# Rescheduling the second-half modulation matmuls, the MLP gate's PSUM placement and the Exp table load around the start of the attention pipeline

A Trainium2 kernel in raw Bass, reviewed for correctness before it was run.

## The reference

~~~python
import numpy as np
import jax
import jax.numpy as jnp
def _softmax(x, axis=-1):
    return jax.nn.softmax(x, axis=axis)
def _gelu(x):
    return jax.nn.gelu(x, approximate=True)
def _silu(x):
    return jax.nn.silu(x)
def _sigmoid(x):
    return jax.nn.sigmoid(x)
def _layernorm(x, axis=-1, eps=1e-05):
    m = jnp.mean(x, axis=axis, keepdims=True)
    v = jnp.var(x, axis=axis, keepdims=True)
    return (x - m) / jnp.sqrt(v + eps)
def _scatter_add(tgt, idx, src, axis=0):
    return tgt.at[idx].add(src)
def _segment_sum(src, seg, n):
    return jax.ops.segment_sum(src, seg, n)
kernel_name = 'mk_adaln_d1_jaxref_r8_71baa8'
def setup_inputs(seed: int=0):
    np.random.seed(seed)
    _w = jnp.asarray
    def _L0_attn_setup():
        import jax, jax.numpy as jnp
        import numpy as np
        HIDDEN = 256
        KEY = 256
        EPS = 1e-05
        key = jax.random.key(seed)
        k1, k2, k3 = jax.random.split(key, 3)
        B, S = (4, 256)
        x = jax.random.normal(k1, (B, S, HIDDEN), dtype=jnp.float32)
        bq = 1.0 / np.sqrt(HIDDEN)
        qkv = jax.random.uniform(k2, (HIDDEN, KEY * 3), minval=-bq, maxval=bq, dtype=jnp.float32)
        bo = 1.0 / np.sqrt(KEY)
        o_proj = jax.random.uniform(k3, (KEY, HIDDEN), minval=-bo, maxval=bo, dtype=jnp.float32)
        gamma = jnp.ones((HIDDEN,), dtype=jnp.float32)
        beta = jnp.zeros((HIDDEN,), dtype=jnp.float32)
        return {'x': x, 'qkv': qkv, 'o_proj': o_proj, 'gamma': gamma, 'beta': beta}
    _L0_attn_in = _L0_attn_setup()
    def _L0_ffn_setup():
        import jax, jax.numpy as jnp
        import numpy as np
        TOP_K = 4
        key = jax.random.key(seed)
        ks = jax.random.split(key, 8)
        B, S, D, E, H, HS = (2, 256, 256, 16, 128, 512)
        scaled = lambda k, shape, fan: jax.random.normal(k, shape, jnp.float32) * fan ** (-0.5)
        return {'x': jax.random.normal(ks[0], (B, S, D), jnp.float32), 'w_router': scaled(ks[1], (D, E), D), 'we1': scaled(ks[2], (E, D, H), D), 'we3': scaled(ks[3], (E, D, H), D), 'we2': scaled(ks[4], (E, H, D), H), 'ws1': scaled(ks[5], (D, HS), D), 'ws3': scaled(ks[6], (D, HS), D), 'ws2': scaled(ks[7], (HS, D), HS)}
    _L0_ffn_in = _L0_ffn_setup()
    _L0_c = _w((lambda *s: np.random.randn(*s).astype(np.float32) * 0.05)(2, 256))
    _L0_wmod = _w((lambda *s: np.random.randn(*s).astype(np.float32) * 0.05)(256, 6 * 256) * 256 ** (-0.5))
    _d = {'L0_attn_x': _L0_attn_in['x'], 'L0_attn_qkv': _L0_attn_in['qkv'], 'L0_attn_o_proj': _L0_attn_in['o_proj'], 'L0_attn_gamma': _L0_attn_in['gamma'], 'L0_attn_beta': _L0_attn_in['beta'], 'L0_ffn_w_router': _L0_ffn_in['w_router'], 'L0_ffn_we1': _L0_ffn_in['we1'], 'L0_ffn_we3': _L0_ffn_in['we3'], 'L0_ffn_we2': _L0_ffn_in['we2'], 'L0_ffn_ws1': _L0_ffn_in['ws1'], 'L0_ffn_ws3': _L0_ffn_in['ws3'], 'L0_ffn_ws2': _L0_ffn_in['ws2'], 'L0_c': _L0_c, 'L0_wmod': _L0_wmod}
    _x0 = _d['L0_attn_x']
    _d['L0_attn_x'] = jax.random.normal(jax.random.fold_in(jax.random.key(seed), 1), (2, 1024, 256), dtype=_x0.dtype)
    del _x0
    return _d
def reference(L0_attn_x, L0_attn_qkv, L0_attn_o_proj, L0_attn_gamma, L0_attn_beta, L0_ffn_w_router, L0_ffn_we1, L0_ffn_we3, L0_ffn_we2, L0_ffn_ws1, L0_ffn_ws3, L0_ffn_ws2, L0_c, L0_wmod):
    def _L0_attn_ref(x, qkv, o_proj, gamma, beta):
        import jax, jax.numpy as jnp
        import numpy as np
        HIDDEN = 256
        KEY = 256
        EPS = 1e-05
        residual = x
        mu = jnp.mean(x, axis=-1, keepdims=True)
        var = jnp.mean((x - mu) ** 2, axis=-1, keepdims=True)
        x_norm = (x - mu) / jnp.sqrt(var + EPS) * gamma + beta
        q = x_norm @ qkv[:, :KEY]
        k = x_norm @ qkv[:, KEY:2 * KEY]
        v = x_norm @ qkv[:, 2 * KEY:]
        scale = 1.0 / jnp.sqrt(jnp.float32(KEY))
        scores = jnp.einsum('bsk,btk->bst', q, k) * scale
        S_len = x.shape[1]
        causal = jnp.tril(jnp.ones((S_len, S_len), dtype=bool))
        scores = jnp.where(causal[None], scores, -jnp.inf)
        attn = jax.nn.softmax(scores, axis=-1)
        out = attn @ v
        out = out @ o_proj
        return out + residual
    def _L0_ffn_ref(x, w_router, we1, we3, we2, ws1, ws3, ws2):
        import jax, jax.numpy as jnp
        import numpy as np
        TOP_K = 4
        B, S, D = x.shape
        T = B * S
        E = w_router.shape[1]
        xt = x.reshape(T, D)
        probs = jax.nn.softmax(xt @ w_router, axis=-1)
        top_w, top_i = jax.lax.top_k(probs, TOP_K)
        top_w = top_w / jnp.sum(top_w, axis=-1, keepdims=True)
        cw = jnp.zeros((T, E), xt.dtype).at[jnp.arange(T)[:, None], top_i].add(top_w)
        g = jax.nn.silu(jnp.einsum('td,edh->teh', xt, we1)) * jnp.einsum('td,edh->teh', xt, we3)
        g = g * cw[:, :, None]
        moe_out = jnp.einsum('teh,ehd->td', g, we2)
        shared = jax.nn.silu(xt @ ws1) * (xt @ ws3) @ ws2
        k = TOP_K
        out = shared / (k + 1) + moe_out * (k / (k + 1))
        return out.reshape(B, S, D)
    x = L0_attn_x
    mod = (_silu(L0_c) @ L0_wmod).reshape(L0_c.shape[0], 6, 1, -1)
    sa, ca, ga, sb, cb, gb = (mod[:, 0], mod[:, 1], mod[:, 2], mod[:, 3], mod[:, 4], mod[:, 5])
    ga = (2 * (ga >= 0) - 1) * jnp.maximum(jnp.abs(ga), 0.25)
    gb = (2 * (gb >= 0) - 1) * jnp.maximum(jnp.abs(gb), 0.25)
    h = _layernorm(x, axis=-1) * (1 + ca) + sa
    x = x + ga * _L0_attn_ref(h, L0_attn_qkv, L0_attn_o_proj, L0_attn_gamma, L0_attn_beta)
    h = _layernorm(x, axis=-1) * (1 + cb) + sb
    x = x + gb * _L0_ffn_ref(h, L0_ffn_w_router, L0_ffn_we1, L0_ffn_we3, L0_ffn_we2, L0_ffn_ws1, L0_ffn_ws3, L0_ffn_ws2)
    return x
_drawn_inputs = setup_inputs
def setup_inputs(seed=0):
    import zlib
    import numpy as np
    out = dict(_drawn_inputs(seed))
    spreads = {'L0_attn_gamma': (1.0, 0.6), 'L0_attn_beta': (0.0, 0.8)}
    factors = {'L0_attn_qkv': 5.127,
     'L0_attn_o_proj': 5.288,
     'L0_ffn_w_router': 3.585,
     'L0_ffn_we1': 3.366,
     'L0_ffn_we3': 3.273,
     'L0_ffn_we2': 3.227,
     'L0_ffn_ws1': 7.321,
     'L0_ffn_ws3': 6.899,
     'L0_ffn_ws2': 6.845}
    for name, (base, spread) in spreads.items():
        noise = np.random.default_rng([zlib.crc32(name.encode()), seed]).standard_normal(out[name].shape)
        drawn = base * np.exp(spread * noise) if base else spread * noise
        out[name] = jnp.asarray(drawn.astype(out[name].dtype))
    for name, factor in factors.items():
        out[name] = (out[name] * factor).astype(out[name].dtype)
    return out
~~~

## The kernel before

This version passed the check below.

Parts that the change does not touch are left out, as marked.

~~~python
from contextlib import ExitStack
import concourse.bass as bass
from concourse import mybir
F32 = mybir.dt.float32
F32R = mybir.dt.float32r
I32 = mybir.dt.int32
U32 = mybir.dt.uint32
ALU = mybir.AluOpType
ACT = mybir.ActivationFunctionType
AX = mybir.AxisListType
PE_ENGINE, SP_ENGINE = mybir.EngineType.PE, mybir.EngineType.SP
P = 128
D = 256
DC = D // P
B, S = 2, 1024
T = B * S
NT = S // P
TILES = B * NT
E = 16
TOPK = 4
H = 128
HS = 512
SH = HS // H
EX = SH + E
TB = 512
NB = T // TB
BT = TB // P
EPS = 1e-5
BANK = 512
MASKED = -1e30
GATE_FLOOR = 0.25
WX = 3 * D
# ... lines 33 to 37 left out
FIRST = -5
LAST = TILES
KEY_SLOTS = NT + 2
ROW = D + 2 * E
CAP = T
XG_ROWS = E * CAP + P
NTL = (T * TOPK - E) // P + E + 1
NPAIR = NTL // 2
UNITS_SH = NB * SH
RING = 4
Y_ROWS = T * (TOPK + 1) + 2 * RING * P
LOADS = ((0, 4), (7, 12), (4, 7), (12, 16))
LOAD_OF = {e: n for n, (first, end) in enumerate(LOADS) for e in range(first, end)}
# ... lines 51 to 56 left out
OWN = 8
RINGED = NPAIR - OWN
def own_loads():
    return sum(len(tiles_of(n)) for n in range(RINGED, NPAIR))
OWN_BEHIND = {5 + 3 * m: RINGED + m for m in range(OWN)}
TAIL = 3
# ... lines 63 to 76 left out
UNITS = BT + 2 * (NT - BT)
PT_RING = 3
# ... lines 79 to 81 left out
NG = TILES // BT
SENDS = {9: 4, 10: 4, 11: 4, 12: 4, 13: 4, 14: 4, 15: 4, 16: 4}
RANKED_AT = (7, 11, 15)
RESIDUAL_BY_VECTOR = 12
# ... lines 86 to 92 left out
POWERS = {}
# ... lines 94 to 99 left out
UNITS_FIRST = 12
def adaln_block(nc, x, qkv, o_proj, gamma, beta, w_router, we1, we3, we2, ws1, ws3, ws2, c_in, wmod, out):
    xg = nc.dram_tensor("xg_rows", (XG_ROWS, ROW), F32, kind="Internal").ap()
    yb = nc.dram_tensor("y_rows", (Y_ROWS, D), F32, kind="Internal").ap()
    ctx = ExitStack()
    with ctx:
        def sem(name):
            return ctx.enter_context(nc.semaphore(name))
        ORIGIN = (nc.sbuf_base + 31) // 32 * 32
        A, Bq, C, X1, HR = 0, 15360, 32768, 40960, 45056
        MISC = 49664
# ... lines 111 to 135 left out
        SCR = A + 13824
# ... lines 137 to 174 left out
        mod_cols = sb("mod_cols", [P, B, 2, DC])
        gate_b = sb("gate_b", [P, B, D])
        ident = sb("ident", [P, P])
        ident_r = sb("ident_r", [P, P], F32R)
        MARKS = free[0]
# ... lines 180 to 230 left out
        KS = KEY_SLOTS * P
        V_HI, Q_HI, V_LO, Q_LO = 0, KEY_SLOTS * D, KEY_SLOTS * D + 2 * D, 2 * KEY_SLOTS * D + 2 * D
# ... lines 233 to 248 left out
        ps = ctx.enter_context(nc.psum_tensor("ps", [P, 8, BANK], F32))
        X0, Y0, Y1, TR = 4, 6, 7, 6
        def score_banks(t):
            return ps[:, 2 * (t % 2):2 * (t % 2) + 2, :].rearrange("p b n -> p (b n)")[:, 0:(t % NT + 1) * P]
# ... lines 253 to 256 left out
        LG_AT, RANK_AT, COUNT_AT = D, D + 4 * E, D + 8 * E
# ... lines 258 to 266 left out
        s_const, s_ones, s_siluc, s_silub, s_gt, s_wt_mm, s_wt_a, s_wt_d = (sem(n) for n in (
            "const", "ones", "siluc", "silub", "gate_chain", "wT_mm", "wT_act", "wT_dve"))
        s_mod1_mm, s_ga_mm, s_cols_mm, s_gb_mm = (sem(n) for n in (
            "mod1_mm", "gate_a_mm", "mod_cols_mm", "gate_b_mm"))
        s_mod1, s_ga_raw, s_ga, s_cols, s_gb_raw = (sem(n) for n in (
            "mod1", "gate_a_raw", "gate_a", "mod_cols", "gate_b_raw"))
        s_gb = sem("gate_b")
        s_table, s_eps = sem("act_table"), sem("eps")
        s_constr, s_wqk_mm, s_wvo_mm, s_wvo_raw, s_wvf = (sem(n) for n in (
# ... lines 276 to 324 left out
        def _(sp):
# ... lines 326 to 351 left out
            sp.wait_ge(s_cols_mm, 1)
            sp.wait_ge(s_gb_mm, B)
            sp.wait_ge(s_wvo_mm, 1)
            for c in range(DC):
# ... lines 356 to 432 left out
        def _(pool):
# ... lines 434 to 464 left out
            READ_BY = {1: "h", 2: "xn", 3: "z2"}
# ... lines 466 to 518 left out
                    router_constants()
                send(SENDS.get(s, 0))
            done(pool, "scores", TILES - 1)
            nc.gpsimd.iota(first_of[:, 0, :].rearrange("p (r n) -> p r n", r=RING),
                           pattern=[[2, RING], [2 * RING, NPAIR // RING]], base=0, channel_multiplier=0,
                           allow_small_or_imprecise_dtypes=True).then_inc(s_mark_const, 1)
            for r in range(RING):
                nc.gpsimd.memset(sent_all[:, :, r:r + 1], 16.0 * loads_of(NPAIR - RING + r)).then_inc(s_mark_const, 1)
            send(TILES * TOPK - sent[0])
            for n in range(NPAIR):
                r = n % RING
                pool.wait_ge(s_ry, n + 1)
                for i in tiles_of(n):
                    nc.gpsimd.indirect_dma_start(
                        out=yb, out_offset=bass.IndirectOffsetOnAxis(ap=dest[:, 2 * n + i:2 * n + i + 1].bitcast(U32), axis=0),
                        in_=y_sb[:, r, i, :], in_offset=None).then_inc(s_back[r], 16)
        @block.scalar
        def _(act):
            def load_modulation(n):
                act.dma_start(wmod_sb[:, :, 2 * n * D:2 * (n + 1) * D],
                              wmod[:, 2 * n * D:2 * (n + 1) * D].rearrange("(c p) n -> p c n", p=P)
                              ).then_inc(s_ld_wmod[n], 16)
            tables = [0]
            def load_table(func):
                act.wait_ge(s_eps, 1)
                if tables[0]:
                    act.wait_ge(s_table, tables[0])
                nc.scalar.activation(table_out[:], eps[:], func).then_inc(s_table, 1)
                tables[0] += 1
            load_modulation(0)
            load_table(ACT.Silu)
            act.wait_ge(s_ld_c, 16)
            nc.scalar.activation(silu_c[:], cols[:, 2:4, :], ACT.Silu).then_inc(s_siluc, 1)
            act.dma_start(o_sb[:], o_proj.rearrange("(c p) n -> p c n", p=P)).then_inc(s_ld_o, 16)
            load_modulation(1)
            load_modulation(2)
            act.wait_ge(s_const, 5)
            nc.scalar.activation(ident_r[:], ident[:], ACT.Copy).then_inc(s_constr, 1)
            nc.scalar.activation(mask_r[:], mask_raw[:], ACT.Copy).then_inc(s_constr, 1)
            act.wait_ge(s_wt_mm, 1)
            nc.scalar.activation(wT_sb[:, 0, :, :], ps[:, 6, :].rearrange("p (k c) -> p k c", k=DC), ACT.Copy
                                 ).then_inc(s_wt_a, 1)
            act.wait_ge(s_wt_mm, 3)
            nc.scalar.activation(wT_sb[:, 2, :, :], ps[:, 5, :].rearrange("p (k c) -> p k c", k=DC), ACT.Copy
                                 ).then_inc(s_wt_a, 1)
            act.wait_ge(s_wqk_mm, 1)
            nc.scalar.activation(wqk_hi, ps[:, 6, :].rearrange("p (c d) -> p c d", c=DC), ACT.Copy,
                                 scale=D ** -0.5).then_inc(s_wqk_hi, 1)
            def wvo_copy():
                act.wait_ge(s_wvo_mm, 1)
                nc.scalar.activation(wT_sb[:, 2, :, :], ps[:, 7, :].rearrange("p (c d) -> p c d", c=DC), ACT.Copy
                                     ).then_inc(s_wvo_raw, 1)
            def wvo_split(b):
                act.wait_ge(s_wvf, b + 1)
                nc.scalar.activation(wvo_hi[:, b, :, :], wT_sb[:, b, :, :], ACT.Copy).then_inc(s_wvo_hi, 1)
            def gate_a_copy():
                act.wait_ge(s_ga_mm, 2)
                nc.scalar.activation(mod_a[:, 1, 2 * D:3 * D], ps[:, 3, 0:D], ACT.Copy).then_inc(s_ga_raw, 1)
            def gate_b_copy():
                act.wait_ge(s_gb_mm, 2)
                nc.scalar.activation(gate_b[:], ps[:, 5, :].rearrange("p (b d) -> p b d", b=B), ACT.Copy
                                     ).then_inc(s_gb_raw, 1)
            def split_shared(e):
                act.wait_ge(s_ld_s, 5 * 16)
                act.wait_ge(s_wvo_lo, B)
                nc.scalar.activation(w_hi_s[:, e, 0:W2], w_raw_s[:, e, 0:W2], ACT.Copy).then_inc(s_whi_s, 1)
            def split_routed(e):
                act.wait_ge(s_ld_w[LOAD_OF[e]], 5 * 16)
                done(act, "pv", TILES - 1)
                nc.scalar.activation(w_hi_r[:, e, :], w_raw_r[:, e, :], ACT.Copy).then_inc(s_whi_r, 1)
            def silu_step(n):
                bank, whole = unit(n)
                act.wait_ge(s_ab, n + 1)
                if n < 2:
                    done(act, "vq", TILES - 1)
                elif n != UNITS_FIRST:
                    act.wait_ge(s_y, before_unit(n) + 1)
                if n == UNITS_FIRST + 1:
                    act.wait_ge(s_shared, UNITS_FIRST // SH)
                nc.scalar.activation(whole, ps[:, bank, :], ACT.Silu).then_inc(s_silu, 1)
            def router_exp(g):
                act.wait_ge(s_shifted, g + 1)
                nc.scalar.activation(cw[:], cw[:], ACT.Exp).then_inc(s_rexp, 1)
            def norm2(t):
                j = place_of(3, t)
                done(act, "shift3", t)
                if t == TILES - 1:
                    act.wait_ge(s_regions, 16 * 5)
                nc.scalar.activation(hrow[:, t, 0:D], x1[:, t, :], ACT.Identity, scale=rstd[:, 2, j:j + 1],
                                     bias=shift[:, 2, t % 4:t % 4 + 1]).then_inc(tl["z2"], 1)
            def norm2_cols(t):
                done(act, "h2T", t)
                done(act, "hlo", t - 2)
                if t == 0:
                    act.wait_ge(s_cols, 1)
                for c in range(DC):
                    last = nc.scalar.activation(h2f[:, t % 2, c, :], ps[:, Y0, c * P:(c + 1) * P], ACT.Identity,
                                                scale=mod_cols[:, t // NT, 1, c:c + 1],
                                                bias=mod_cols[:, t // NT, 0, c:c + 1])
                last.then_inc(tl["h2f"], 1)
            def norm2_hi(t):
                b, j = divmod(t, BT)
                done(act, "h2f", t)
                nc.scalar.activation(h2T_hi[:, b, :, j * P:(j + 1) * P], h2f[:, t % 2, :, :], ACT.Copy
                                     ).then_inc(tl["hhi"], 1)
            def norm2_rows(t):
                done(act, "h2T", t + 1)
                nc.scalar.activation(hrow[:, t, 0:D], ps[:, Y0, D:2 * D], ACT.Copy).then_inc(tl["h2row"], 1)
            def norm1_rows(t):
                done(act, "shift2", t)
                done(act, "xT", t - 2)
                nc.scalar.activation(xn[:, t % 2, :], h[:, t % 2, :], ACT.Identity,
                                     scale=rstd[:, 1, place_of(2, t):place_of(2, t) + 1], bias=shift[:, 1, t % 4:t % 4 + 1]
                                     ).then_inc(tl["xn"], 1)
            for s in range(FIRST, LAST + 1):
                if s == -2:
                    wvo_copy()
                if s == 1:
                    gate_b_copy()
                if 0 <= s - 4:
                    norm2_cols(s - 4)
                if s == LAST:
                    norm2(s - 3)
                    norm2_rows(s - 5)
                t = s - 1
                if 0 <= t < TILES:
                    for u, first, n in units_of(t):
                        done(act, "pT", u)
                        if u >= PT_RING:
                            done(act, "pv", tile_of_unit(u - PT_RING))
                        nc.scalar.activation(pT_hi[:, u % PT_RING, 0:n * P], ps[:, X0 + u % 2, 0:n * P],
                                             ACT.Copy).then_inc(tl["pthi"], 1)
                if s == LAST:
                    router_exp(NG - 2)
                    load_table(ACT.Silu)
                    silu_step(0)
                if 0 <= s - 5 and s < LAST:
                    norm2_rows(s - 5)
                if 0 <= s - 3 and s < LAST:
                    norm2(s - 3)
                if 0 <= s - 4:
                    norm2_hi(s - 4)
                t = s + 2
                if 0 <= t < TILES:
                    at = slot_of(t) * P
                    done(act, "xT", t)
                    if t == 0:
                        act.wait_ge(s_ld_cols, 32)
                    done(act, "xlo", t - 2)
                    for c in range(DC):
                        last = nc.scalar.activation(xf[:, t % 2, c, :], ps[:, Y0, c * P:(c + 1) * P], ACT.Identity,
                                                    scale=cols[:, 0, c:c + 1], bias=cols[:, 1, c:c + 1])
                    last.then_inc(tl["xf"], 1)
                    done(act, "xf", t)
                    if t >= KEY_SLOTS:
                        done(act, "scores", NT - 1)
                    nc.scalar.activation(xnT_hi[:, :, at:at + P], xf[:, t % 2, :, :], ACT.Copy
                                         ).then_inc(tl["xhi"], 1)
                t = s
                if 0 <= t < TILES:
                    done(act, "negmax", t)
                    if t >= 2:
                        done(act, "pT", units_of(t - 2)[-1][0])
                    done(act, "rinv", t - 4)
                    nc.scalar.activation(probs[:, t % 2, 0:(t % NT + 1) * P], score_banks(t), ACT.Exp,
                                         bias=negmax[:, t % 4:t % 4 + 1],
                                         accum_out=rowsum[:, t % 4:t % 4 + 1]).then_inc(tl["exp"], 1)
                t = s + 1
                if 0 <= t < TILES:
                    done(act, "vq", t)
                    done(act, "scores", t - 2)
                    if t >= KEY_SLOTS:
                        done(act, "pv", NT - 1)
                    nc.scalar.activation(vq(V_HI, Q_HI, t), ps[:, Y1, :].rearrange("p (two x) -> p two x", two=2),
                                         ACT.Copy).then_inc(tl["vqhi"], 1)
                if s == -1:
                    gate_a_copy()
                if 0 <= s + 3 < TILES:
                    norm1_rows(s + 3)
                if s == -2:
                    wvo_split(0)
                    load_table(ACT.Exp)
                if s == 5:
                    wvo_split(1)
                if s - 1 in RANKED_AT and s < LAST:
                    router_exp(RANKED_AT.index(s - 1))
                if 12 <= s < 12 + SH:
                    split_shared(s - 12)
            norm2(TILES - 2)
            norm2_cols(TILES - 3)
            norm2_rows(TILES - 4)
            silu_step(1)
            norm2(TILES - 1)
            norm2_cols(TILES - 2)
            norm2_rows(TILES - 3)
            norm2_hi(TILES - 3)
            norm2_hi(TILES - 2)
            splits = {3: [0, 1], 4: [2, 3], 5: [4, 5], 6: [6, 7], 7: [8, 9], 8: [10, 11], 9: [12], 10: [13, 14], 11: [15]}
            for n in range(2, UNITS_FIRST):
                silu_step(n)
                if n == 2:
                    norm2_cols(TILES - 1)
                    norm2_rows(TILES - 2)
                    norm2_hi(TILES - 1)
                if n == 3:
                    norm2_rows(TILES - 1)
                if n == 2:
                    router_exp(NG - 1)
                    load_table(ACT.Silu)
                for e in splits.get(n, []):
                    split_routed(e)
            def x_hi(n):
                act.wait_ge(s_rxT, n + 1)
                nc.scalar.activation(xT_hi[:, n % 2].rearrange("p i c t -> p (i c t)"), ps[:, 6 + n % 2, :], ACT.Copy
                                     ).then_inc(s_rxhi, 1)
            def g_rows_hi(n):
                act.wait_ge(s_rgT, n + 1)
                nc.scalar.activation(gT_hi[:, n % 2].rearrange("p i t -> p (i t)"), ps[:, 2 + n % 2, 0:2 * P],
                                     ACT.Copy).then_inc(s_rghi, 1)
            def silu_rows(n):
                act.wait_ge(s_rgu, n + 1)
                nc.scalar.activation(r_silu[:, n % 2], ps[:, n % 2, :].rearrange("p (i w) -> p i w", i=2)[:, :, 0:H],
                                     ACT.Silu).then_inc(s_rsilu, 1)
            def y_rows(n):
                r = n % RING
                act.wait_ge(s_rdown, n + 1)
                if n >= RING:
                    act.wait_ge(s_back[r], 16 * loads_of(n - RING))
                nc.scalar.activation(y_sb[:, r].rearrange("p i d -> p (i d)"), ps[:, 4 + n % 2, :], ACT.Copy
                                     ).then_inc(s_ry, 1)
            silu_step(UNITS_FIRST)
# ... lines 750 to 764 left out
        def _(dve):
# ... lines 766 to 822 left out
            def wvo_split(b):
                dve.wait_ge(s_wvo_hi, b + 1)
                nc.vector.tensor_tensor(wvo_lo[:, b, :, :], wT_sb[:, b, :, :], wvo_hi[:, b, :, :].bitcast(F32),
                                        ALU.subtract).then_inc(s_wvo_lo, 1)
            def modulation2():
                dve.wait_ge(s_cols_mm, 1)
                for half in range(2):
# ... lines 830 to 833 left out
            def gate_b_chain():
                dve.wait_ge(s_gb_raw, 1)
                dve.wait_ge(s_ga, 2)
                gate(gate_b[:], gate_b[:], gate_tmp[:]).then_inc(s_gb, 1)
            def stats(n, src, t):
                done(dve, f"stat{n}", t - 4)
# ... lines 840 to 1027 left out
            def shared_out(b):
                dve.wait_ge(s_y, SH * (b + 1))
                gate_ = gate_b[:, b * TB // S:b * TB // S + 1, :].broadcast_to((P, BT // 2, D))
                if b == 0:
                    dve.wait_ge(s_gb, 1)
# ... lines 1033 to 1054 left out
            def gate_of(b, n):
                return gate_b[:, b * TB // S:b * TB // S + 1, :].broadcast_to((P, n, D))
            def scale(b):
                y = whole(b)[0]
# ... lines 1059 to 1139 left out
            stats_end(2, 3, "shift2")
            modulation2()
            for s in range(0, LAST + 1):
                t = s - 1
                if 0 <= t < TILES:
                    for u, first, n in units_of(t):
                        done(dve, "pthi", u)
                        nc.vector.tensor_tensor(pT_lo[:, u % PT_RING, 0:n * P], ps[:, X0 + u % 2, 0:n * P],
                                                pT_hi[:, u % PT_RING, 0:n * P].bitcast(F32), ALU.subtract
                                                ).then_inc(tl["ptlo"], 1)
# ... lines 1150 to 1306 left out
        def _(pe):
            def split3(dst, w, x_, first, last):
                nc.tensor.matmul(dst, w[0], x_[0], start=first, stop=False)
                nc.tensor.matmul(dst, w[0], x_[1], start=False, stop=False)
                return nc.tensor.matmul(dst, w[1], x_[0], start=False, stop=last)
            def modulation(dst, n0, n1, b):
                for c in range(DC):
                    last = nc.tensor.matmul(dst, silu_b[:, b, c, :], wmod_sb[:, c, n0:n1], start=(c == 0),
                                            stop=(c == DC - 1))
                return last
            def turning():
                pe.wait_ge(s_const, 4)
                for _ in range(9):
                    nc.tensor.matmul(ps[:, X0, 0:P], ident[:], ident[:], start=True, stop=True)
            turning()
            pe.wait_ge(s_silub, 2)
            pe.wait_ge(s_ld_wmod[0], 16)
            modulation(ps[:, 0, :], 0, 2 * D, 0).then_inc(s_mod1_mm, 1)
            pe.wait_ge(s_const, 5)
            pe.wait_ge(s_ld_qkv, 16)
# ... lines 1327 to 1331 left out
                last.then_inc(s_wt_mm, 1)
            pe.wait_ge(s_wt_a, 1)
            pe.wait_ge(s_wt_d, 1)
            for c in range(DC):
                for k in range(DC):
                    last = nc.tensor.matmul(ps[:, 6, c * D:(c + 1) * D], wT_sb[:, 0, k, c * P:(c + 1) * P],
                                            wT_sb[:, 1, k, :], start=(k == 0), stop=(k == DC - 1))
            last.then_inc(s_wqk_mm, 1)
            pe.wait_ge(s_ld_wmod[1], 16)
            modulation(ps[:, 2, 0:D], 2 * D, 3 * D, 0).then_inc(s_ga_mm, 1)
            pe.wait_ge(s_wt_a, 2)
            pe.wait_ge(s_ld_o, 16)
            for c in range(DC):
                for k in range(DC):
                    last = nc.tensor.matmul(ps[:, 7, c * D:(c + 1) * D], wT_sb[:, 2, k, c * P:(c + 1) * P],
                                            o_sb[:, k, :], start=(k == 0), stop=(k == DC - 1))
            last.then_inc(s_wvo_mm, 1)
            def modulation1():
                pe.wait_ge(s_silub, 4)
                modulation(ps[:, 1, :], 0, 2 * D, 1).then_inc(s_mod1_mm, 1)
            def gate_a():
                modulation(ps[:, 3, 0:D], 2 * D, 3 * D, 1).then_inc(s_ga_mm, 1)
            def modulation2():
                pe.wait_ge(s_ld_wmod[2], 16)
                for half in range(2):
                    for m in range(DC):
                        n0 = (3 + half) * D + m * P
                        for c in range(DC):
                            last = nc.tensor.matmul(ps[:, 4, (half * DC + m) * B:(half * DC + m + 1) * B],
                                                    wmod_sb[:, c, n0:n0 + P], silu_c[:, :, c],
                                                    start=(c == 0), stop=(c == DC - 1))
                last.then_inc(s_cols_mm, 1)
            def gate_b(b):
                modulation(ps[:, 5, b * D:(b + 1) * D], 5 * D, 6 * D, b).then_inc(s_gb_mm, 1)
            def transpose_back(t):
                if t < TILES:
                    done(pe, "z2", t)
                    done(pe, "xf", min(t + 5, TILES - 1))
                done(pe, "h2f", t - 1)
                done(pe, "h2row", t - 2)
                if t < TILES:
                    for c in range(DC):
                        last = nc.tensor.transpose(ps[:, Y0, c * P:(c + 1) * P], hrow[:, t, c * P:(c + 1) * P],
                                                   ident[:])
                if t > 0:
                    for c in range(DC):
                        last = nc.tensor.transpose(ps[:, Y0, D + c * P:D + (c + 1) * P], h2f[:, (t - 1) % 2, c, :],
                                                   ident[:])
                last.then_inc(tl["h2T"], 1)
            def logits(t, to):
                done(pe, "h2f", t)
                if t == 0:
                    pe.wait_ge(s_ld_wr, 16)
                for c in range(DC):
                    last = nc.tensor.matmul(to, h2f[:, t % 2, c, :], wr[:, c, :], start=(c == 0), stop=(c == DC - 1))
                return last
            def rank(g, to):
                pe.wait_ge(s_chosen, g + 1)
                pe.wait_ge(s_ones2, 11)
                if g > 0:
                    pe.wait_ge(s_carry, g)
                by_tile = to.rearrange("p (t e) -> p t e", e=E)
                nc.tensor.matmul(to, earlier[:], chosen[:].rearrange("p t e -> p (t e)"), start=True, stop=False)
                for t in range(BT - 1):
                    nc.tensor.matmul(by_tile[:, t + 1:, :], ones[:],
                                     chosen[:, t:t + 1, :].broadcast_to((P, BT - 1 - t, E)), start=False, stop=False,
                                     skip_group_check=True)
# ... lines 1399 to 1415 left out
                    done(pe, "exp", TILES - 1)
                first = unit(n)[0]
                for bank, to in ((first, w1_at), (first + 1, w3_at)):
                    if n == 0 and to is w3_at:
                        done(pe, "x1", TILES - 2)
                    for c in range(DC):
                        cols_ = slice(to(c), to(c) + H)
                        last = split3(ps[:, bank, :], (w_hi_s[:, e, cols_], w_lo_s[:, e, cols_]),
                                      (h2T_hi[:, b, c, :], h2T_lo[:, b, c, :]), c == 0, c == DC - 1)
                last.then_inc(s_ab, 1)
            def down(n, tiles=range(BT)):
                b, e = divmod(n, SH)
                pe.wait_ge(s_g, n + 1)
                for j in tiles:
                    if e == 0 and 0 < b < NB - 1 and j % 2 == 0:
                        pe.wait_ge(s_gated, 2 * (b - 1) + j // 2 + 1)
                    to = ps[:, 4 + j // 2, j % 2 * D:(j % 2 + 1) * D]
                    tok = slice(j * P, (j + 1) * P)
                    last = nc.tensor.matmul(to, unit(n)[1][:, tok], w_raw_s[:, e, W2:WX],
                                            start=(e == 0 and b < NB - 1 and j % 2 == 0), stop=(e == SH - 1),
                                            skip_group_check=True)
                if BT - 1 in tiles or n == UNITS_SH - 1:
                    last.then_inc(s_y, 1)
            def place_sum(k, first):
                pe.wait_ge(s_yin[max(k, 1) - 1][NB - 1], 32 if k < 2 else 16)
                for j in range(BT):
                    nc.tensor.matmul(ps[:, 4 + j // 2, j % 2 * D:(j % 2 + 1) * D], ident[:],
                                     y_in[k][:, (NB - 1) * BT + j, :], start=(first and j % 2 == 0), stop=False,
                                     skip_group_check=True)
            for s in range(FIRST, LAST + 1):
                if s == -1:
                    modulation1()
                    gate_a()
                if s == 0:
                    gate_b(0)
                    gate_b(1)
                t = s - 1
                if 0 <= t < TILES:
                    if t == 0:
                        pe.wait_ge(s_cols, 1)
                    if t == 1:
                        pe.wait_ge(s_gb_raw, 1)
                    done(pe, "exp", t)
                    for u, first, n in units_of(t):
                        done(pe, "ptlo", u - 2)
                        for j in range(n):
                            last = nc.tensor.transpose(ps[:, X0 + u % 2, j * P:(j + 1) * P],
                                                       probs[:, t % 2, (first + j) * P:(first + j + 1) * P], ident[:])
                        last.then_inc(tl["pT"], 1)
                t = s
                if 0 <= t < TILES:
                    done(pe, "vqlo", t)
                    done(pe, "exp", t - 2)
                    if t == 0:
                        pe.wait_ge(s_constr, 2)
                        pe.wait_ge(s_mod1, 2)
                    if t == 1:
                        pe.wait_ge(s_ga, 1)
                    row0, i = t // NT * NT, t % NT
                    for first in range(0, i + 1, BT):
                        end = min(first + BT, i + 1)
                        dst = ps[:, 2 * (t % 2) + first // BT, :]
                        own = end == i + 1
                        if first > 0:
                            done(pe, "x1", t - 2)
                        for off, slot, n in key_runs(row0 + first, row0 + end):
                            masked = own and first + off + n == end
                            keys = slice(slot * P, (slot + n) * P)
                            for c in range(DC):
                                last = split3(dst[:, off * P:(off + n) * P],
                                              (qT_hi[:, t % 2, c, :], qT_lo[:, t % 2, c, :]),
                                              (xnT_hi[:, c, keys], xnT_lo[:, c, keys]), c == 0,
                                              c == DC - 1 and not masked)
                        if own:
                            last = nc.tensor.matmul(dst[:, (i - first) * P:(i - first + 1) * P], ident_r[:],
                                                    mask_r[:], start=False, stop=True)
                    last.then_inc(tl["scores"], 1)
                t = s + 2
                if 0 <= t < TILES:
                    done(pe, "xn", t)
                    done(pe, "xf", t - 1)
                    done(pe, "h2f", t - 6)
                    done(pe, "h2row", t - 7)
                    if t == 0:
                        pe.wait_ge(s_wqk_lo, 1)
                    for c in range(DC):
                        last = nc.tensor.transpose(ps[:, Y0, c * P:(c + 1) * P], xn[:, t % 2, c * P:(c + 1) * P],
                                                   ident[:])
                    last.then_inc(tl["xT"], 1)
                if s == -1:
                    modulation2()
                t = s + 1
                if 0 <= t < TILES:
                    done(pe, "xlo", t)
                    done(pe, "vqlo", t - 1)
                    if t % NT == 0:
                        pe.wait_ge(s_wvo_lo, t // NT + 1)
                    tok = slice(slot_of(t) * P, (slot_of(t) + 1) * P)
                    for c in range(DC):
                        split3(ps[:, Y1, 0:D], (xnT_hi[:, c, tok], xnT_lo[:, c, tok]),
                               (wvo_hi[:, t // NT, c, :], wvo_lo[:, t // NT, c, :]), c == 0, c == DC - 1)
                    for m in range(DC):
                        for c in range(DC):
                            last = split3(ps[:, Y1, D + m * P:D + (m + 1) * P],
                                          (wqk_hi[:, c, m * P:(m + 1) * P], wqk_lo[:, c, m * P:(m + 1) * P]),
                                          (xnT_hi[:, c, tok], xnT_lo[:, c, tok]), c == 0, c == DC - 1)
                    last.then_inc(tl["vq"], 1)
                if s == LAST:
                    gate_up(1)
                    transpose_back(s - 3)
                t = s - 1
                if 0 <= t < TILES:
                    done(pe, "x1", t - 2)
                    if t == 0:
                        pe.wait_ge(s_mod1, 4)
                    if t == 1:
                        pe.wait_ge(s_ga_raw, 1)
                    if t in RANKED_AT:
                        rank(RANKED_AT.index(t), pv_side(t, RANK_AT, BT * E))
                    if t >= 3:
                        logits(t - 3, pv_side(t, LG_AT, E))
                    row0, i = t // NT * NT, t % NT
                    for u, first, n in units_of(t):
                        done(pe, "ptlo", u)
                        for j in range(n):
                            slot = slot_of(row0 + first + j)
                            last = split3(pv_out(t),
                                          [m[:, u % PT_RING, j * P:(j + 1) * P] for m in (pT_hi, pT_lo)],
                                          [m[:, slot, :] for m in (v_hi, v_lo)],
                                          first + j == 0, first + j == i)
                    last.then_inc(tl["pv"], 1)
                if 0 <= s - 3 and s < LAST:
                    transpose_back(s - 3)
                if s == LAST - 1:
                    done(pe, "exp", TILES - 2)
                    gate_up(0)
            def last_logits(t):
                done(pe, "x1", TILES - 1)
                done(pe, "lg", t - 1)
                logits(t, ps[:, Y1, LG_AT + (t - (TILES - 4)) * E:LG_AT + (t - (TILES - 4) + 1) * E]
                       ).then_inc(s_lg_mm, 1)
            transpose_back(TILES - 2)
            down(0)
            last_logits(TILES - 3)
            for n in range(2, UNITS_FIRST):
                gate_up(n)
                if n == 2:
                    last_logits(TILES - 2)
                    transpose_back(TILES - 1)
                    down(1)
                    last_logits(TILES - 1)
                if n == 3:
                    transpose_back(TILES)
                if n == 4:
                    done(pe, "lg", TILES - 1)
                    tile_places()
                    rank(NG - 1, ps[:, Y1, RANK_AT:RANK_AT + BT * E])
                if n == 7:
                    done(pe, "h2row", TILES - 1)
                    tile_values()
                if n >= 4:
                    down(n - 2)
            down(UNITS_FIRST - 2)
            gate_up(UNITS_FIRST)
            HELD = 24
# ... lines 1581 to 1664 left out
_INS = ['L0_attn_x', 'L0_attn_qkv', 'L0_attn_o_proj', 'L0_attn_gamma', 'L0_attn_beta', 'L0_ffn_w_router',
        'L0_ffn_we1', 'L0_ffn_we3', 'L0_ffn_we2', 'L0_ffn_ws1', 'L0_ffn_ws3', 'L0_ffn_ws2', 'L0_c', 'L0_wmod']
_OUTS = [((B, S, D), 'float32')]
def kernel(**inputs):
# ... lines 1669 to 1674 left out
    for name in _INS:
        a = _np.ascontiguousarray(inputs[name])
        arrays[f"in_{name}_dram"] = a
        args.append(nc.dram_tensor(f"in_{name}_dram", a.shape, _mybir.dt.from_np(a.dtype), kind="ExternalInput").ap())
    for i, (shape, dtype) in enumerate(_OUTS):
        dt = _mybir.dt.from_np(_np.dtype(dtype))
        args.append(nc.dram_tensor(f"out_{i}_dram", shape, dt, kind="ExternalOutput").ap())
# ... lines 1682 to 1685 left out
~~~

## The change

The change shortens the start of the attention loop on TensorE and ScalarE. The Exp table load moves up to directly after the only early Silu, and `modulation2()` and the two `gate_b` products move behind the first `vq`, the second `vq` and the first `pv`, where TensorE would otherwise wait. The two gate products no longer fill bank 5. Each takes the upper half (`D:2*D`) of a probability-transpose bank, which the first two tiles leave free because they need at most 256 columns, and one ScalarE copy at step 2 collects both halves.

~~~diff
--- before.py
+++ after.py
@@ -548,8 +548,9 @@
             load_modulation(0)
             load_table(ACT.Silu)
             act.wait_ge(s_ld_c, 16)
             nc.scalar.activation(silu_c[:], cols[:, 2:4, :], ACT.Silu).then_inc(s_siluc, 1)
+            load_table(ACT.Exp)
             act.dma_start(o_sb[:], o_proj.rearrange("(c p) n -> p c n", p=P)).then_inc(s_ld_o, 16)
             load_modulation(1)
             load_modulation(2)
             act.wait_ge(s_const, 5)
@@ -575,9 +576,9 @@
                 act.wait_ge(s_ga_mm, 2)
                 nc.scalar.activation(mod_a[:, 1, 2 * D:3 * D], ps[:, 3, 0:D], ACT.Copy).then_inc(s_ga_raw, 1)
             def gate_b_copy():
                 act.wait_ge(s_gb_mm, 2)
-                nc.scalar.activation(gate_b[:], ps[:, 5, :].rearrange("p (b d) -> p b d", b=B), ACT.Copy
+                nc.scalar.activation(gate_b[:], ps[:, X0:X0 + B, D:2 * D], ACT.Copy
                                      ).then_inc(s_gb_raw, 1)
             def split_shared(e):
                 act.wait_ge(s_ld_s, 5 * 16)
                 act.wait_ge(s_wvo_lo, B)
@@ -632,9 +633,9 @@
                                      ).then_inc(tl["xn"], 1)
             for s in range(FIRST, LAST + 1):
                 if s == -2:
                     wvo_copy()
-                if s == 1:
+                if s == 2:
                     gate_b_copy()
                 if 0 <= s - 4:
                     norm2_cols(s - 4)
                 if s == LAST:
@@ -696,9 +697,8 @@
                 if 0 <= s + 3 < TILES:
                     norm1_rows(s + 3)
                 if s == -2:
                     wvo_split(0)
-                    load_table(ACT.Exp)
                 if s == 5:
                     wvo_split(1)
                 if s - 1 in RANKED_AT and s < LAST:
                     router_exp(RANKED_AT.index(s - 1))
@@ -1361,9 +1361,9 @@
                                                     wmod_sb[:, c, n0:n0 + P], silu_c[:, :, c],
                                                     start=(c == 0), stop=(c == DC - 1))
                 last.then_inc(s_cols_mm, 1)
             def gate_b(b):
-                modulation(ps[:, 5, b * D:(b + 1) * D], 5 * D, 6 * D, b).then_inc(s_gb_mm, 1)
+                modulation(ps[:, X0 + b, D:2 * D], 5 * D, 6 * D, b).then_inc(s_gb_mm, 1)
             def transpose_back(t):
                 if t < TILES:
                     done(pe, "z2", t)
                     done(pe, "xf", min(t + 5, TILES - 1))
@@ -1445,16 +1445,13 @@
             for s in range(FIRST, LAST + 1):
                 if s == -1:
                     modulation1()
                     gate_a()
-                if s == 0:
-                    gate_b(0)
-                    gate_b(1)
                 t = s - 1
                 if 0 <= t < TILES:
                     if t == 0:
                         pe.wait_ge(s_cols, 1)
-                    if t == 1:
+                    if t == 2:
                         pe.wait_ge(s_gb_raw, 1)
                     done(pe, "exp", t)
                     for u, first, n in units_of(t):
                         done(pe, "ptlo", u - 2)
@@ -1501,10 +1498,8 @@
                     for c in range(DC):
                         last = nc.tensor.transpose(ps[:, Y0, c * P:(c + 1) * P], xn[:, t % 2, c * P:(c + 1) * P],
                                                    ident[:])
                     last.then_inc(tl["xT"], 1)
-                if s == -1:
-                    modulation2()
                 t = s + 1
                 if 0 <= t < TILES:
                     done(pe, "xlo", t)
                     done(pe, "vqlo", t - 1)
@@ -1519,8 +1514,12 @@
                             last = split3(ps[:, Y1, D + m * P:D + (m + 1) * P],
                                           (wqk_hi[:, c, m * P:(m + 1) * P], wqk_lo[:, c, m * P:(m + 1) * P]),
                                           (xnT_hi[:, c, tok], xnT_lo[:, c, tok]), c == 0, c == DC - 1)
                     last.then_inc(tl["vq"], 1)
+                if s == -1:
+                    modulation2()
+                if s == 0:
+                    gate_b(0)
                 if s == LAST:
                     gate_up(1)
                     transpose_back(s - 3)
                 t = s - 1
@@ -1543,8 +1542,10 @@
                                           [m[:, u % PT_RING, j * P:(j + 1) * P] for m in (pT_hi, pT_lo)],
                                           [m[:, slot, :] for m in (v_hi, v_lo)],
                                           first + j == 0, first + j == i)
                     last.then_inc(tl["pv"], 1)
+                if s == 1:
+                    gate_b(1)
                 if 0 <= s - 3 and s < LAST:
                     transpose_back(s - 3)
                 if s == LAST - 1:
                     done(pe, "exp", TILES - 2)
~~~

## The check

The check is the build for the chip, then a run in the instruction-level simulator with its race detector on. The run must end, and the outputs must be finite and agree with the reference within bounds. The ways it can end:

A. it passes
B. a data race: two accesses to the same memory (SBUF, PSUM or DRAM) that nothing orders, a PSUM bank conflict among them
C. a semaphore race: a wait that different increments can meet, or an increment or clear that is not ordered with a wait and can change what the wait sees
D. deadlock or hang: instructions wait on each other for ever, whether the build finds the cycle, the simulator stops, or the run times out
E. NaN or inf turns up in an output or on the way
F. wrong values: finite, but they differ from the reference by more than the check allows
G. a read of memory that was never written or still holds another tile's data, or an access out of bounds
H. the build refuses the kernel: no space, an operand or instruction that the hardware rules do not allow, or a check of the builder such as low-precision accumulation
I. the chip stops the program with an error

## The review, before the run

**PSUM banks 4 and 5 (highest risk).** `X0` is 4. `gate_b(0)` now writes bank 4, columns 256:512, and `gate_b(1)` writes bank 5, columns 256:512. The probability transposes use `ps[:, X0 + u % 2, 0:n * P]`. Tile 0 is unit 0 (bank 4, 0:128), tile 1 is unit 1 (bank 5, 0:256), and tile 2 is unit 2 (bank 4, 0:384). By bytes, of these three only tile 2 reaches the gate columns, and `if t == 2: pe.wait_ge(s_gb_raw, 1)` guards that.

Banks are another matter. The Trainium skill's PSUM page says that TensorE writing and another engine reading the same bank and quadrant collide even at disjoint columns.

- **Bank 5, step 2.**
  - TensorE issues `gate_b(1)` at the end of s=1. It then issues the transposes of tile 1 into bank 5, columns 0:256.
  - Their waits are `done(pe, "exp", t)` with t=1 and `ptlo` of unit -1, which is vacuous.
  - ScalarE runs `gate_b_copy()` at the top of s=2, after `exp(1)`, and reads `ps[:, X0:X0 + B, D:2 * D]`, which includes bank 5. Its only wait is `s_gb_mm >= 2`, met just before those transposes.
  - Nothing orders the TensorE write and the ScalarE read. The old `t == 1` wait did, and it has moved to t=2.
- **Bank 4, step 0.**
  - `modulation2()` leaves columns 0:8 of bank 4 for VectorE, which reads them after `s_cols_mm`.
  - `gate_b(0)` writes bank 4 at s=0, but `pe.wait_ge(s_cols, 1)` comes only at s=1.
  - TensorE's waits in between are `vqlo(0)`, `s_constr`, `s_mod1`, `xn(2)`, `xf(1)` and `xlo(1)`. VectorE calls `modulation2()` last before its loop, so `xlo(1)` and `vqlo(0)` probably precede it and give no order. That prologue is not shown.

The passing version appears to guard whole banks. `xT` writes only `Y0` columns 0:D, yet waits `done(pe, "h2row", t - 7)`, whose reader touches D:2D. `last_logits` waits `lg(t-1)` although each tile has its own 16 columns. Both waits look unnecessary unless the bank is the unit of conflict.

**Other bank orders, safe.** `pT(0)` into bank 4 precedes `pthi(0)`, which precedes `gate_b_copy` on ScalarE. `pT(2)` is guarded. Nothing else uses bank 5 between setup and `gate_b(1)`.

**Accumulation flags.** Each gate group is two back-to-back matmuls with start on c=0. No other open group shares the bank, so clearing the bank's bits loses nothing.

**Counts.** `s_gb_mm` still reaches 2, `s_gb_raw` 1, `s_cols_mm` 1. `s_table` still goes Silu, Exp, Silu, Silu with the same totals, and each `load_table` waits for the previous count.

**Tables.** The only Silu before the final phase is `silu_c`, which precedes the early Exp load. Copy and Identity are filler in every set.

**Deadlock.** `gate_b(1)` needs `pv(0)`, hence `ptlo(0)` at VectorE step 1. `gate_b_copy` now also follows `exp(1)`, which needs `negmax(1)`. If the hidden VectorE loop calls `gate_b_chain()` at s=1 before `negmax(1)`, there is a cycle. At the end of s=1 or later there is none. SP's `s_gb_mm` wait is met later, but no early producer appears to depend on it.

**SBUF lifetimes.** `wmod_sb` and `silu_b` are read later than before. SP waits for `s_cols_mm` and `s_gb_mm`, which covers what is visible. A hidden overlay of `silu_b` that relied on the old position cannot be excluded.

**Shapes and numerics.** The source `[128, 2, 256]` matches `gate_b`; b=0 is in bank 4 and b=1 in bank 5. The arithmetic is unchanged.

The place that deserves the least trust is tile 1's transposes into bank 5 beside `gate_b_copy`. If the detector compared bytes only, the visible PSUM accesses would be clean.

A 26%, B 61%, C 1%, D 7%, E 1%, F 2%, G 1%, H 1%, I 0%

Forecast: B

## The result

The version failed with a data race.

~~~text
PsumBankConflict: PSUM bank conflict (core 0): DVE READ(ps) and the earlier PE WRITE(ps) both use PSUM bank 4, partitions 0-31, and nothing orders them: the earlier instruction is PE instruction #96 and engine DVE is only synchronized with PE instructions through #67. Two engines may not access one 2048-byte PSUM bank within the same 32-partition quadrant at the same time, reads included and whether or not their bytes overlap (here partitions 0-127 on PE and 0-127 on DVE): the bank is one single-ported RAM per partition and the hardware does not arbitrate. On trn2 the NEFF runs to completion and NRT reports TRAINIUM_NC_ERROR_TYPE_PSUM_COLLISION (NRT_EXEC_COMPLETED_WITH_ERR, code 1004), a colliding read can return corrupted data and a colliding Activation or DVE write is mostly dropped; measured for every pairing of a PE write, an Activation read or write and a DVE read or write in one block, clean across quadrants and across banks. Order the two with a semaphore wait, or put them on different banks. (neuron-cc's scheduler fences such pairs, in a pass concourse does not run; Tile serializes the accesses to each PSUM bank.)
Prior Instruction I-5062 :  PE Matmult out=[dt.float32@ps_set+2304:[[4096, 128], [1, 256]]] in=[dt.float32@wmod_sb_56_set+2816:[[3072, 128], [1, 256]], dt.float32@silu_b_65_set+128:[[512, 128], [1, 128]]] start_tensor_calc=False stop_tensor_calc=True tile_size=(128, 128) tile_position=(0, 0)  update:S[gate_b_mm]++1
Current Instruction I-3515 : DVE TensorScalarPtr wait:S[mod_cols_mm]>=1 out=[dt.float32@mod_cols_98_set:[[8, 128], [4, 2]]] in=[dt.float32@ps_set+2048:[[4096, 128], [1, 2]], 0] op0=AluOpType.add reverse0=False op1=AluOpType.bypass reverse1=False apply_transpose=False is_tensor_scalar_addr=False is_scalar_tensor_tensor=False is_tensor_tensor_scan=False negate_second_output=False 
~~~

## The repair

A later version passed the same check. Against the failing version:

~~~diff
--- before.py
+++ after.py
@@ -571,19 +571,19 @@
                                      ).then_inc(s_wvo_raw, 1)
             def wvo_split(b):
                 act.wait_ge(s_wvf, b + 1)
                 nc.scalar.activation(wvo_hi[:, b, :, :], wT_sb[:, b, :, :], ACT.Copy).then_inc(s_wvo_hi, 1)
             def gate_a_copy():
                 act.wait_ge(s_ga_mm, 2)
                 nc.scalar.activation(mod_a[:, 1, 2 * D:3 * D], ps[:, 3, 0:D], ACT.Copy).then_inc(s_ga_raw, 1)
             def gate_b_copy():
                 act.wait_ge(s_gb_mm, 2)
-                nc.scalar.activation(gate_b[:], ps[:, X0:X0 + B, D:2 * D], ACT.Copy
+                nc.scalar.activation(gate_b[:], ps[:, 3, :].rearrange("p (b d) -> p b d", b=B), ACT.Copy
                                      ).then_inc(s_gb_raw, 1)
             def split_shared(e):
                 act.wait_ge(s_ld_s, 5 * 16)
                 act.wait_ge(s_wvo_lo, B)
                 nc.scalar.activation(w_hi_s[:, e, 0:W2], w_raw_s[:, e, 0:W2], ACT.Copy).then_inc(s_whi_s, 1)
             def split_routed(e):
                 act.wait_ge(s_ld_w[LOAD_OF[e]], 5 * 16)
                 done(act, "pv", TILES - 1)
                 nc.scalar.activation(w_hi_r[:, e, :], w_raw_r[:, e, :], ACT.Copy).then_inc(s_whi_r, 1)
@@ -1356,19 +1356,19 @@
                 for half in range(2):
                     for m in range(DC):
                         n0 = (3 + half) * D + m * P
                         for c in range(DC):
                             last = nc.tensor.matmul(ps[:, 4, (half * DC + m) * B:(half * DC + m + 1) * B],
                                                     wmod_sb[:, c, n0:n0 + P], silu_c[:, :, c],
                                                     start=(c == 0), stop=(c == DC - 1))
                 last.then_inc(s_cols_mm, 1)
             def gate_b(b):
-                modulation(ps[:, X0 + b, D:2 * D], 5 * D, 6 * D, b).then_inc(s_gb_mm, 1)
+                modulation(ps[:, 3, b * D:(b + 1) * D], 5 * D, 6 * D, b).then_inc(s_gb_mm, 1)
             def transpose_back(t):
                 if t < TILES:
                     done(pe, "z2", t)
                     done(pe, "xf", min(t + 5, TILES - 1))
                 done(pe, "h2f", t - 1)
                 done(pe, "h2row", t - 2)
                 if t < TILES:
                     for c in range(DC):
                         last = nc.tensor.transpose(ps[:, Y0, c * P:(c + 1) * P], hrow[:, t, c * P:(c + 1) * P],
@@ -1444,20 +1444,18 @@
                                      skip_group_check=True)
             for s in range(FIRST, LAST + 1):
                 if s == -1:
                     modulation1()
                     gate_a()
                 t = s - 1
                 if 0 <= t < TILES:
                     if t == 0:
                         pe.wait_ge(s_cols, 1)
-                    if t == 2:
-                        pe.wait_ge(s_gb_raw, 1)
                     done(pe, "exp", t)
                     for u, first, n in units_of(t):
                         done(pe, "ptlo", u - 2)
                         for j in range(n):
                             last = nc.tensor.transpose(ps[:, X0 + u % 2, j * P:(j + 1) * P],
                                                        probs[:, t % 2, (first + j) * P:(first + j + 1) * P], ident[:])
                         last.then_inc(tl["pT"], 1)
                 t = s
                 if 0 <= t < TILES:
@@ -1512,29 +1510,30 @@
                     for m in range(DC):
                         for c in range(DC):
                             last = split3(ps[:, Y1, D + m * P:D + (m + 1) * P],
                                           (wqk_hi[:, c, m * P:(m + 1) * P], wqk_lo[:, c, m * P:(m + 1) * P]),
                                           (xnT_hi[:, c, tok], xnT_lo[:, c, tok]), c == 0, c == DC - 1)
                     last.then_inc(tl["vq"], 1)
                 if s == -1:
                     modulation2()
                 if s == 0:
+                    pe.wait_ge(s_ga_raw, 1)
                     gate_b(0)
                 if s == LAST:
                     gate_up(1)
                     transpose_back(s - 3)
                 t = s - 1
                 if 0 <= t < TILES:
                     done(pe, "x1", t - 2)
                     if t == 0:
                         pe.wait_ge(s_mod1, 4)
                     if t == 1:
-                        pe.wait_ge(s_ga_raw, 1)
+                        pe.wait_ge(s_gb_raw, 1)
                     if t in RANKED_AT:
                         rank(RANKED_AT.index(t), pv_side(t, RANK_AT, BT * E))
                     if t >= 3:
                         logits(t - 3, pv_side(t, LG_AT, E))
                     row0, i = t // NT * NT, t % NT
                     for u, first, n in units_of(t):
                         done(pe, "ptlo", u)
                         for j in range(n):
                             slot = slot_of(row0 + first + j)
~~~

## Which parts matter

Each of these was run through the same check:

- the repair without its part at lines 1453 to 1454 (from `if t == 2:`) of the failing version: passed the check
- the repair without its part at lines 1521 to 1521 (from `gate_b(0)`) of the failing version: passed the check
- the repair without its part at lines 1531 to 1531 (from `pe.wait_ge(s_ga_raw, 1)`) of the failing version: passed the check
- only the part of the repair at lines 1365 to 1365 (from `modulation(ps[:, X0 + b, D:2 * D], 5 * D, 6 * D, b).then_inc(s_gb_mm, `) of the failing version: read memory that it had not written, or went out of bounds ("RuntimeError: Attempt to read data for psum tensor ps (id: 1) accessed memory that's partially uninitialized")
- the repair without its part at lines 580 to 580 (from `nc.scalar.activation(gate_b[:], ps[:, X0:X0 + B, D:2 * D], ACT.Copy`) of the failing version: read memory that it had not written, or went out of bounds ("RuntimeError: Attempt to read data for psum tensor ps (id: 1) accessed memory that's partially uninitialized")
- only the part of the repair at lines 580 to 580 (from `nc.scalar.activation(gate_b[:], ps[:, X0:X0 + B, D:2 * D], ACT.Copy`) of the failing version: failed with a data race, as before

## Why

The tool names two instructions.

- **The write.** It goes to `ps_set+2304`. Since 2304 = 4·512 + 256, that is bank 4 from column 256. Its `wmod_sb` offset 2816 is 1536 + 5·256, which is c=1, and its `silu_b` offset 128 is b=0, c=1. It increments `gate_b_mm`, so it is the second matmul of `gate_b(0)`.
- **The read.** It is on VectorE at `ps_set+2048`, which is bank 4 from column 0. It waits for `mod_cols_mm`, so it is the evacuation of TensorE's `modulation2()`.

The numbers #67 and #96 can be counted out in TensorE's program if each matmul or transpose counts as one.

- The visible setup gives 9 (`turning`), 2, 4, 2 and 4. Step -2 adds 2 for `xT`. Step -1 adds 2, 2, 2, 18 (`vq`) and 8 (`modulation2`). That sums to 55. The left-out `wT` lines would supply the other 12, which fits three groups of four. #67 is then the last matmul of `modulation2()`, which increments `s_cols_mm`.
- Step 0 then issues 7 for `scores` (three products for each of two chunks, plus the mask), 2 for `xT`, 18 for `vq` and 2 for `gate_b(0)`. That makes 29, and 67 + 29 = 96.

VectorE's wait therefore covers TensorE only up to the end of `modulation2()`. TensorE ran on through `gate_b(0)` into the same bank before VectorE had read it.

The wait that protects the read is `if t == 0: pe.wait_ge(s_cols, 1)`. It stands at s=1, ahead of the first transposes into bank 4. In the passing version that was early enough, because the gates went to bank 5. `modulation(ps[:, X0 + b, D:2 * D], ...)` put a bank-4 write at s=0, ahead of that wait. The columns are disjoint, but the bank is the same.

The repair moves both gate products, and the copy that reads them, to bank 3. `modulation2()` does not use that bank. This is a cure, because the two accesses no longer share a bank. The two moves must go together: either without the other made the simulator refuse an uninitialized PSUM read or left the original race.

The other three parts are not needed for the check, each taken singly. The visible code shows why.

- **`pe.wait_ge(s_ga_raw, 1)` before `gate_b(0)`.** TensorE at s=0 already waits for `xn` of tile 2. ScalarE issues `norm1_rows(2)` after `gate_a_copy()` in step -1.
- **`s_gb_raw` at t=1.** The first `pv` after it already waits for `ptlo(1)`. That waits for `pthi(1)`, which ScalarE issues after `gate_b_copy()` in step 2.
- **Removing the wait at t=2.** It only drops a guard on bank 4, which the gates no longer use.

Leaving out all three at once was not run.

A smaller repair is `pe.wait_ge(s_cols, 1)` directly before `gate_b(0)` (not run). It should remove the reported conflict at the cost of a possible TensorE stall.

It would leave the second suspect. Tile 1's transposes write bank 5 at s=2 while `gate_b_copy()` reads banks 4 and 5, and no visible wait orders the two. The simulator stopped before that point and the repair moves the gates and their copy to bank 3, so no run settles whether that pair would also have been reported.

## On a chip

Yes, if the two accesses overlap in time. The Trainium skill's PSUM page reports that a TensorE write and a VectorE access in one bank and quadrant raise PSUM_COLLISION (status 1004) even at disjoint columns, and that colliding reads mostly return wrong data. Here the corrupted read would land in `mod_cols`, which `norm2_cols` uses as scale and bias; whether the overlap happens on a given run depends on timing, which nothing shown settles.

## The review in hindsight

The review chose the right letter. It also described the reported pair: "`gate_b(0)` writes bank 4 at s=0, but `pe.wait_ge(s_cols, 1)` comes only at s=1." The deciding step was to treat the whole bank as the unit of conflict. It took that from the page it cites and supported it from the existing waits on `h2row` and `lg`, which guard columns that do not overlap.

Its ranking did not put the reported pair first. It gave "the least trust" to tile 1's transposes into bank 5 beside `gate_b_copy`, and kept bank 4 second because VectorE's `modulation2()` only "probably" follows `xlo(1)` and `vqlo(0)`. The bank 4 pair comes two steps earlier in TensorE's program, so it would be met first. The old placement was a further clue: the `s_cols` wait stood just before what had been the next bank-4 write, so any bank-4 write placed ahead of it lost that guard.

Its doubts about the deadlock and the lifetimes of `wmod_sb` and `silu_b` are closed by the repair. It keeps those moves unchanged and passes.

## What to carry to other kernels

When a matmul's PSUM destination moves, list every earlier reader of the new bank and find the wait that frees it; that wait must stand ahead of the new write in TensorE's order, not only ahead of the write it used to guard. Free columns in a bank are not enough, because accesses by two engines conflict per bank and 32-partition quadrant. Move the producer and the evacuating copy together: here moving only the product made the copy read PSUM that was never written, and moving only the copy left the race.
